# A change to a kernel

A Trainium2 kernel in raw Bass. Each change is traced through the code before it is run; then its result is given, and at the end why.

## The inputs

The reference program's inputs, by name, type and shape:

~~~text
x: float32 [2, 256, 256]
ctx_2048: float32 [2, 512, 256]
L0_attn_W_q: float32 [256, 256]
L0_attn_W_kv: float32 [256, 256]
L0_attn_W_o: float32 [256, 256]
L0_xattn_wq: float32 [256, 2048]
L0_xattn_wk: float32 [256, 512]
L0_xattn_wv: float32 [256, 512]
L0_xattn_wo: float32 [2048, 256]
L0_xattn_wk_ctx: float32 [256, 512]
L0_xattn_wv_ctx: float32 [256, 512]
L0_xattn_q_norm_w: float32 [128]
L0_xattn_k_norm_w: float32 [128]
L0_ffn_w_gate: float32 [1024, 256]
L0_ffn_w_up: float32 [1024, 256]
L0_ffn_w_down: float32 [256, 1024]
~~~

## The kernel

This version passes the check below. Parts that the changes do not touch are left out, as marked.

~~~python
from contextlib import ExitStack
import concourse.bass as bass
from concourse import mybir
F32 = mybir.dt.float32
F32R = mybir.dt.float32r
F16 = mybir.dt.float16
BF16 = mybir.dt.bfloat16
F8 = mybir.dt.float8e4
U32 = mybir.dt.uint32
I32 = mybir.dt.int32
ALU = mybir.AluOpType
ACT = mybir.ActivationFunctionType
AX = mybir.AxisListType
P = 128
B, L, D, T = 2, 256, 256, 512
SH, SD = 16, 16
NH, NKV, HD = 16, 4, 128
REP = NH // NKV
F = 1024
MXB = 32
TT = B * L // P
KD = D // P
CT = T // P
KT = CT + L // P
NG = B * NKV
W = 512
UNITS = [(kt, qb) for kt in range(KT) for qb in range(2) if kt < KT - 1 or qb == 1]
NU = len(UNITS)
PBUF, SBANKS, LAG = 4, 3, 2
VW = HD + 1
WSCALE = 256.0
RMS_EPS, LN_EPS = 1e-6, 1e-5
EXPONENT = 0x7F800000
LIMIT = 60.0
# ... lines 35 to 41 stand in the diff
        return i // CT, i % CT, False, 0
    return (i - B * CT) // 2, CT + (i - B * CT) % 2, True, (i - B * CT) % 2
def prologue_order():
    order = [("combine", 0), ("project", 0), ("project", 1), ("split", 0), ("root", 0), ("split", 1), ("project", 2),
             ("project", 3), ("unit", 0), ("unit", 1), ("split", 2), ("cumsum", 0), ("root", 1), ("kv_project", 0),
             ("product", 0), ("kv_scale", 0), ("spectrum_turn", 0), ("spectrum_turn", 1), ("unit", 2), ("unit", 3),
             ("kv_project", 1), ("attn_out", 0), ("attn_out", 1), ("norm", 0), ("norm", 1), ("kv_scale", 1),
             ("scale", 0), ("scale", 1), ("x1_turn", 0), ("x1_turn", 1),
             ("cumsum", 1), ("kv_turn", 0), ("kv_project", 2), ("product", 1), ("split", 3),
# ... lines 51 to 61 stand in the diff
            return ctx.enter_context(nc.sbuf_tensor(name, shape, dt))
        def sem(name):
            return ctx.enter_context(nc.semaphore(name))
        table = sb("table", [P, 3 * P], F32)
        ident, wqn, wkn = (table[:, m * P:(m + 1) * P] for m in range(3))
        ones = sb("ones", [P, P], F32)
# ... lines 68 to 74 stand in the diff
        norm_a = small[:, 36:164].rearrange("p (t c) -> p t c", t=TT)
        rms = small[:, 164:196].rearrange("p (i c) -> p i c", i=4)
# ... lines 77 to 85 stand in the diff
        x_tok = sb("x_tok", [P, TT, D], F32)
        x1 = sb("x1", [P, TT, D], F32)
        x1_pair = sb("x1_pair", [P, 2, KD, B * L], F16)
        w_down_t = sb("w_down_t", [P, F // P, D], BF16)
        w_gate_up_t = pair[:, 4:6].rearrange("p s c n -> p (s c n)").bitcast(BF16).rearrange("p (k n) -> p k n", k=KD)
# ... lines 91 to 93 left out
        rot_in = sb("rot_in", [P, 2, W], F32)
        rot_a = sb("rot_a", [P, 2, W], F32)
# ... lines 96 to 103 stand in the diff
        rope_in = scratch[:, 8192:8832]
        causal = rope_in[:, 0:P]
# ... lines 106 to 114 left out
        m_out = scratch[:, 6528:7296].rearrange("p (j n) -> p j n", j=3)
        tri = scratch[:, 7296:7424]
# ... lines 117 to 133 stand in the diff
        def o_place(qb, h):
            return (3 + qb, h) if h < 3 else (5, qb)
# ... lines 136 to 138 left out
        def half16(bank):
            return bank.bitcast(BF16)
        S = {n: sem(n) for n in (
            "d_table d_w_in d_xt d_dft d_w_ot d_idft_tri d_x d_out "
            "combine_out spec_out spec_turn_out k_out v_out k_high x1_high split_high exp_done norm_root "
# ... lines 144 to 150 stand in the diff
        ).split()}
        ring_in = [sem(f"ring_in{i}") for i in range(RING)]
        order = prologue_order()
        block = ctx.enter_context(nc.Block())
        def ring_arrived(eng, c):
            eng.wait_ge(ring_in[c % RING], 16 * (c // RING + 1))
# ... lines 157 to 173 left out
        def _(sp):
            sp.dma_start(w_in[:, 0], a["w_q"].rearrange("(t p) i -> p t i", p=P)).then_inc(S["d_w_in"], 16)
            sp.dma_start(w_in[:, 1], a["w_kv"].rearrange("(t p) i -> p t i", p=P)).then_inc(S["d_w_in"], 16)
            for c in range(CHUNKS):
                if c >= RING:
                    prev = c - RING
                    if prev < FFN:
                        sp.wait_ge(S["split_low"], prev + 1)
                    else:
                        sp.wait_ge(S["w_quantised"], prev - FFN + 1)
                src = chunk_source(c)
                sp.dma_start(ring[:, c % RING].rearrange("p (k n) -> p k n", k=src.shape[1]), src)\
# ... lines 186 to 192 stand in the diff
            pool.memset(ones[:], 1.0).then_inc(S["pool_consts"], 1)
            pool.memset(minus_half, -0.5).then_inc(S["pool_consts"], 1)
# ... lines 195 to 197 left out
            def ln_inverse():
                i = ln[0]
                ln[0] += 1
                var = mean_var[:, i % 2, 1:2]
                pool.wait_ge(S["ln_stats"], i + 1)
                pool.tensor_scalar(var, var, LN_EPS, None, ALU.add).then_inc(S["ln_var"], 1)
                pool.wait_ge(S["ln_var"], i + 1)
                pool.tensor_tensor(var, var, minus_half[:, 0:1], ALU.pow).then_inc(S["ln_inv"], 1)
            def rms_inverse(i, slot, k):
                pool.wait_ge(S[k + "_sum"], i + 1)
                pool.tensor_scalar(rms[:, slot, 0:4], rms_in[:, slot, :], 1.0 / HD, RMS_EPS * WSCALE ** 2,
                                   ALU.mult, ALU.add).then_inc(S[k + "_var"], 1)
# ... lines 210 to 215 stand in the diff
                if roped:
                    pool.tensor_tensor(rot_a[:, buf], rot_a[:, buf], rot_b[:, buf], ALU.add).then_inc(S[k + "_added"], 1)
                    pool.wait_ge(S[k + "_added"], roped)
                pool.wait_ge(S[k + "_inv"], i + 1)
                u = rot_a[:, buf].rearrange("p (h d) -> p h d", h=REP)
# ... lines 221 to 253 stand in the diff
            act.dma_start(xt, a["x_t"].rearrange("(k p) n -> p k n", p=P)).then_inc(S["d_xt"], 16)
            act.dma_start(w_ot, a["w_ot"].rearrange("(t p) n -> p t n", p=P)).then_inc(S["d_w_ot"], 16)
# ... lines 256 to 259 left out
            act.dma_start(x_tok[:], a["x"].rearrange("(t p) n -> p t n", p=P)).then_inc(S["d_x"], 16)
            def take_projection(i, k, bank, buf):
# ... lines 262 to 274 stand in the diff
                elif what == "project":
                    act.wait_ge(S["projected"], i + 1)
# ... lines 277 to 289 left out
                elif what == "kv_project":
                    b, kt, _, _ = item_place(i)
                    if i >= 2:
                        act.wait_ge(S["k_roped"], i - 1)
                    else:
                        act.wait_ge(S["norm_sum"], TT)
# ... lines 296 to 299 left out
                elif what == "kv_turn":
                    b, kt, _, _ = item_place(i)
                    act.wait_ge(S["k_turned"], i + 1)
                    act.copy(kt_h[:, b, :, kt * P:(kt + 1) * P], ps[:, 4 + i % 2].rearrange("p (g n) -> p g n", g=NKV))\
                        .then_inc(S["k_high"], 1)
                elif what == "x1_turn":
# ... lines 306 to 326 stand in the diff
                    act.wait_ge(S["pv_done"], u - PBUF + 1)
                act.activation(p_f[:, u % PBUF], scores_bank(u), ACT.Exp, bias=shift, scale=HD ** -0.5)\
                    .then_inc(S["exp_done"], 1)
            def o_high(n):
# ... lines 331 to 333 left out
                act.copy(o_pair[:, 0], ps[:, 6:8].rearrange("p c n -> p (c n)")).then_inc(S["o_high"], 1)
            def ffn_take(f):
                act.wait_ge(S["ffn_turned"], f + 1)
                src = half16(ps[:, 7])
                if f < 4:
                    act.copy(w_gate_up_t[:, :, f * W:(f + 1) * W], src.rearrange("p (k n) -> p k n", k=KD))\
                        .then_inc(S["ffn_turn_out"], 1)
# ... lines 341 to 368 stand in the diff
            def step(ins, name):
                count[name] = count.get(name, 0) + 1
                ins.then_inc(S[name], 1)
                dve.wait_ge(S[name], count[name])
            dve.wait_ge(S["d_table"], 32)
            swapped = [w.rearrange("p (c d) -> p c d", c=2)[:, ::-1, :] for w in (wqn, wkn)]
            for m, w in enumerate((wqn, wkn)):
                straight = w.rearrange("p (c d) -> p c d", c=2)
                for half in range(2):
                    dst = [rope[:, 2 * m + s, half * P:(half + 1) * P].rearrange("p (c d) -> p c d", c=2) for s in (0, 1)]
# ... lines 379 to 386 left out
            def split_low(c, high, scale):
                dst, h = pair[:, c, 1], pair[:, c, 0]
                ring_arrived(dve, c)
                if c < ACT_SPLITS:
                    dve.wait_ge(S["split_high"], high)
                else:
                    dve.wait_ge(S["split_high_p"], high)
                dve.scalar_tensor_tensor(out=dst, in0=ring[:, c % RING], scalar=scale, in1=h,
                                         op0=ALU.mult, op1=ALU.subtract).then_inc(S["split_low"], 1)
# ... lines 396 to 400 left out
                    step(dve.tensor_tensor(y, bank, src, ALU.add), "residual")
# ... lines 402 to 409 left out
            def layer_norm(src, bank, dst, y, done):
                norm_stats(src, bank, y)
                norm_scale(ln[0] - 1, src if bank is None else y, dst, done)
            def heads(v):
                return v.rearrange("p (h c d) -> p h c d", h=4, c=2)
            def rotate(i, k, slot, buf, table_row, half):
                dve.wait_ge(S[k + "_out"], i + 1)
                dve.tensor_reduce(rms_in[:, slot, :], squares[:, buf].rearrange("p (h d) -> p h d", h=4), AX.X, ALU.add)\
                    .then_inc(S[k + "_sum"], 1)
                src = heads(rot_in[:, buf])
                if table_row is None:
                    w = wkn.unsqueeze(1).broadcast_to([P, 4, HD])
                    dve.tensor_tensor(rot_a[:, buf].rearrange("p (h d) -> p h d", h=4),
                                      rot_in[:, buf].rearrange("p (h d) -> p h d", h=4), w, ALU.mult)\
                        .then_inc(S[k + "_roped"], 1)
                    return
                def row(r):
                    return rope[:, r, half * P:(half + 1) * P].rearrange("p (c d) -> p c d", c=2)\
                        .unsqueeze(1).broadcast_to([P, 4, 2, HD // 2])
                dve.tensor_tensor(heads(rot_a[:, buf]), src, row(table_row), ALU.mult)
                if k == "k" and i >= B * CT + 2:
# ... lines 431 to 444 stand in the diff
                                      squares[:, i % 2].rearrange("p (m a h s) -> p m h a s", m=4, a=2, h=8), AX.XY, ALU.add)\
# ... lines 446 to 482 left out
                elif what == "x1_turn":
                    dve.wait_ge(S["x1_high"], i + 1)
                    dve.tensor_tensor(x1_pair[:, 1, :, i * P:(i + 1) * P],
                                      ps[:, 6 + i % 2, 0:256].rearrange("p (k n) -> p k n", k=KD),
                                      x1_pair[:, 0, :, i * P:(i + 1) * P], ALU.subtract).then_inc(S["x1_low"], 1)
                elif what == "kv_scale":
                    _, _, seq, half = item_place(i)
                    if i >= 2:
                        dve.wait_ge(S["k_turned"], i - 1)
                    rotate(i, "k", i % 2, i % 2, 2 if seq else None, half)
                elif what == "kv_turn":
                    b, kt, _, _ = item_place(i)
# ... lines 495 to 512 stand in the diff
                    dve.wait_ge(S["o_turned"], n)
                for bank in (3, 4, 5):
# ... lines 515 to 517 left out
                    dst = o_tok[:, bank - 3, 0:3] if bank < 5 else o_tok[:, :, 3]
                    step(dve.reciprocal(inverse, o[:, :, HD]), "recip")
                    dve.tensor_tensor(dst, o[:, :, 0:HD], inverse.unsqueeze(2).broadcast_to([P, slots, HD]), ALU.mult)\
                        .then_inc(S["drained"], 1)
            def o_low(n):
                dve.wait_ge(S["o_high"], n + 1)
                dve.tensor_tensor(o_pair[:, 1], ps[:, 6:8].rearrange("p c n -> p (c n)"), o_pair[:, 0], ALU.subtract)\
                    .then_inc(S["o_low"], 1)
            def add_heads(n):
                b = n // NKV
                dve.wait_ge(S["wo_done"], n + 1)
                if n % NKV:
                    dve.wait_ge(S["attn_added"], n)
                res = x1[:, 2 * b:2 * b + 2].rearrange("p t n -> p (t n)")
                dve.scalar_tensor_tensor(out=res, in0=ps[:, 7], scalar=WSCALE ** -2, in1=res, op0=ALU.mult, op1=ALU.add)\
# ... lines 533 to 540 stand in the diff
                dve.tensor_scalar(inv.bitcast(I32), top.bitcast(I32), -1.0, float((254 + inv_exp) << 23), ALU.mult, ALU.add)
                step(dve.tensor_scalar(sc, top, scale, None, ALU.mult), name)
            def per_block(v, nb):
                return v[:, 0:nb].unsqueeze(2).broadcast_to([P, nb, MXB])
            def quantise_weight(f, part):
                c = FFN + f
                y = ring[:, c % RING]
# ... lines 548 to 620 stand in the diff
            def three(dst, lhs, rhs, start, stop):
                pe.matmul(dst, lhs[0], rhs[0], start=start, stop=False)
                pe.matmul(dst, lhs[0], rhs[1], start=False, stop=False)
# ... lines 624 to 629 stand in the diff
                    pe.wait_ge(S["d_dft"], 16)
                    for it in range(KD):
# ... lines 632 to 665 left out
                elif what == "spectrum_turn":
                    bank, half = 6 + i % 2, i % 2
# ... lines 668 to 690 left out
                elif what == "kv_project":
                    b, kt, seq, half = item_place(i)
# ... lines 693 to 698 left out
                    for m, name in enumerate(("k_projected", "v_projected")):
                        if m == 1 and i >= 2:
                            pe.wait_ge(S["v_out"], i - 1)
                        for k in range(KD):
                            if seq:
                                t0 = (2 * b + half) * P
# ... lines 705 to 709 left out
                elif what == "kv_turn":
                    if i >= 2:
                        pe.wait_ge(S["k_low"], i - 1)
                    pe.wait_ge(S["k_scaled"], i + 1)
# ... lines 714 to 736 stand in the diff
                if u >= SBANKS:
                    pe.wait_ge(S["exp_done"], u - SBANKS + 1)
                elif u == 0:
                    pe.wait_ge(S["k_out"], ITEMS)
                    pe.wait_ge(S["v_out"], ITEMS)
                if u % NU == 0:
                    pe.wait_ge(S["q_low"], 2 * n + 2)
                    pe.wait_ge(S["k_low"], ITEMS)
# ... lines 745 to 750 left out
                last.then_inc(S["scored"], 1)
# ... lines 752 to 774 left out
            def project_heads(n):
                g = n % NKV
                take(7)
                pe.wait_ge(S["o_low"], n + 1)
                pe.wait_ge(S["split_low"], WO + g + 1)
                for qb in range(2):
                    for h in range(REP):
                        cols = slice(qb * W + h * P, qb * W + (h + 1) * P)
# ... lines 783 to 786 left out
            def ffn_turn(f):
                take(7)
                pe.wait_ge(S["w_quantised"], f + 1)
                bank = half16(ps[:, 7])
                for t in range(8):
                    src = ((t % 4) * 256 + (t // 4) * P) if f < 4 else t * P
# ... lines 793 to 801 stand in the diff
                    scores(u)
                    if n + 1 < NG and t == 2:
                        q_project(2 * (n + 1) + 1)
                    if u >= LAG:
# ... lines 806 to 852 stand in the diff
    causal = np.where(i[:, None] > i[None, :], np.float32(-1e30), np.float32(0)).astype(np.float32)
# ... lines 854 to 864 left out
    inv = [np.cos(w) / SD, np.where(k == 0, (-1.0) ** t, -np.cos(w)) / SD, -np.sin(w) / SD]
# ... lines 866 to 872 left out
def kernel(**inputs):
# ... lines 874 to 877 left out
    ident, rope, dft, idft, tri = _tables(np)
    norm = [np.broadcast_to(g[f"L0_xattn_{n}_norm_w"], (P, HD)) for n in "qk"]
# ... lines 880 to 894 left out
~~~

## The check

Each version is built for the chip and then run in the instruction-level simulator with its race detector on. The run must end, and the outputs must be finite and agree with the reference within bounds. A version can fail by a data race, a semaphore race, a deadlock, NaN or inf, wrong values, a read of memory that it has not written, or a refusal by the build. The simulator fills memory that was never written with NaN and refuses most reads of bytes that still belong to an earlier tile.

## Change 1, to the kernel above

~~~diff
--- before.py
+++ after.py
@@ -35,7 +35,7 @@
 CTX0, WKC, WVC, CTX1, WK, WV, WQ, WO, FFN = 0, 1, 2, 3, 4, 5, 6, 10, 14
 CHUNKS = 20
 RING = 3
-ACT_SPLITS = 4
+ACT_SPLITS = WQ + 2
 ITEMS = B * CT + TT
 def item_place(i):
     if i < B * CT:
@@ -51,11 +51,33 @@
              ("spectrum_turn", 2), ("spectrum_turn", 3), ("kv_scale", 2), ("kv_turn", 1), ("kv_project", 3), ("attn_out", 2), ("attn_out", 3),
              ("kv_scale", 3), ("norm", 2), ("norm", 3), ("kv_turn", 2), ("kv_project", 4), ("scale", 2), ("scale", 3),
              ("kv_scale", 4), ("x1_turn", 2), ("x1_turn", 3)]
-    for c, i in zip((4, 5, 6, 7, 8, 9, None), range(5, ITEMS)):
+    for c, i in zip((4, 5, 6, 7) + (None,) * 4, range(5, ITEMS + 2)):
+        if i < ITEMS:
+            order += [("kv_project", i), ("kv_turn", i - 2), ("kv_scale", i)]
+        else:
+            order += [("q_project", i - ITEMS), ("kv_turn", i - 2), ("q_scale", i - ITEMS)]
         if c is not None:
             order.append(("split", c))
-        order += [("kv_project", i), ("kv_turn", i - 2), ("kv_scale", i)]
-    return order + [("kv_turn", ITEMS - 2), ("kv_turn", ITEMS - 1)]
+    return order + [("q_turn", 0), ("q_turn", 1)]
+SPLIT_AT = dict(zip((0, 2, 5, 6, 8, 10), range(ACT_SPLITS, FFN)))
+QUANTISE_AT = {(1 + k // 6, (0, 4, 5, 7, 8, 10)[k % 6]): divmod(k, 4) for k in range(24)}
+FFN_TURN_AT = {(1, 10): 0, (2, 10): 1, (3, 0): 2, (3, 10): 3, (4, 10): 4, (5, 0): 5}
+FFN_AT = {
+    (4, 9): [("norm", 0, 0, 0)], (4, 10): [("quantise_x", 0, 0, 0)],
+    (5, 0): [("norm", 1, 0, 0)], (5, 1): [("quantise_x", 1, 0, 0)],
+    (5, 3): [("turn_x", 0, 0, 6)], (5, 4): [("gate_up", 0, 0, 7)], (5, 10): [("gate_up", 0, 1, 7)],
+    (6, 0): [("gate_up", 0, 2, 6)], (6, 3): [("gate_up", 0, 3, 6)], (6, 4): [("turn_x", 1, 0, 7)],
+    (6, 5): [("silu", 0, 0, 0)], (6, 7): [("quantise_i", 0, 0, 0)], (6, 10): [("turn_i", 0, 0, 7)],
+    (7, 0): [("down", 0, 0, 6)], (7, 1): [("gate_up", 1, 0, 7), ("finish", 0, 0, 6)], (7, 2): [("gate_up", 1, 1, 6)],
+    (7, 3): [("gate_up", 1, 2, 7)], (7, 4): [("gate_up", 1, 3, 6)],
+    (7, 5): [("silu", 1, 0, 0)], (7, 7): [("quantise_i", 1, 0, 0)], (7, 9): [("turn_i", 1, 0, 6)], (7, 10): [("down", 1, 0, 6), ("finish", 1, 0, 6)],
+}
+FFN_LAST = [("norm", 2, 0, 0), ("norm", 3, 0, 0), ("quantise_x", 2, 0, 0), ("turn_x", 2, 0, 4), ("quantise_x", 3, 0, 0)]
+FFN_LAST += [("gate_up", 2, c, c) for c in range(4)]
+FFN_LAST += [("silu", 2, 0, 0), ("turn_x", 3, 0, 3)]
+FFN_LAST += [("gate_up", 3, c, 4 + c) for c in range(4)]
+FFN_LAST += [("silu", 3, 0, 4), ("quantise_i", 2, 0, 0), ("turn_i", 2, 0, 0), ("down", 2, 0, 1), ("quantise_i", 3, 0, 4),
+             ("finish", 2, 0, 1), ("turn_i", 3, 0, 2), ("down", 3, 0, 3), ("finish", 3, 0, 3)]
 def decoder_layer(nc, a, out):
     with ExitStack() as ctx:
         def sb(name, shape, dt):
@@ -68,7 +90,7 @@
         ident_b = sb("ident_b", [P, P], BF16)
         causal_b = sb("causal_b", [P, P], BF16)
         rope = sb("rope", [P, 4, 256], F32)
-        small = sb("small", [P, 352], F32)
+        small = sb("small", [P, 448], F32)
         shift = small[:, 0:1]
         bound = small[:, 1:4]
         minus_half = small[:, 4:8]
@@ -77,9 +99,8 @@
         stats = small[:, 196:208].rearrange("p (i c) -> p i c", i=2)
         mean_var = small[:, 208:212].rearrange("p (i c) -> p i c", i=2)
         rowsum = small[:, 212:220]
-        block_max = small[:, 228:260]
-        block_inv = small[:, 260:292]
-        block_scale = small[:, 292:324]
+        block_w = [small[:, o:o + 32] for o in (228, 260, 292)]
+        block_a = [small[:, o:o + 32] for o in (352, 384, 416)]
         rms_in = small[:, 324:340].rearrange("p (i c) -> p i c", i=4)
         ring = sb("ring", [P, RING, 1024], F32)
         pair = sb("pair", [P, FFN, 2, 1024], F16)
@@ -96,8 +117,8 @@
         rot_b = sb("rot_b", [P, 2, W], F32)
         squares = sb("squares", [P, 2, W], F32)
         o_pair = sb("o_pair", [P, 2, 1024], F16)
-        scratch = sb("scratch", [P, 10752], F32)
-        tail = scratch[:, 5120:10752]
+        scratch = sb("scratch", [P, 11008], F32)
+        tail = scratch[:, 5120:11008]
         p_f = scratch[:, 0:PBUF * W].rearrange("p (i n) -> p i n", i=PBUF)
         o_tok = scratch[:, 2048:3072].rearrange("p (q h d) -> p q h d", q=2, h=REP)
         qt = scratch[:, 3072:5120].bitcast(F16).rearrange("p (i c n) -> p i c n", i=2, c=2)
@@ -117,17 +138,17 @@
         prod = scratch[:, 0:1024].rearrange("p (h n) -> p h n", h=2)
         prod_t = scratch[:, 1024:1792].rearrange("p (i j n) -> p i j n", i=2, j=3)
         y_ln = scratch[:, 7424:7936].rearrange("p (i n) -> p i n", i=2)
-        silu = tail[:, 0:1024]
-        inter = tail[:, 1024:2048]
+        silu = (tail[:, 0:1024], ring[:, 0])
+        up = tail[:, 1024:2048]
         y8 = tail[:, 2048:2304].bitcast(F8)
         clipped = tail[:, 2304:2816].bitcast(BF16)
-        iq = tail[:, 2816:3328].bitcast(BF16)
-        xq_t = tail[:, 3328:3456].bitcast(BF16).rearrange("p (k n) -> p k n", k=KD)
-        iq_t = tail[:, 3456:3968].bitcast(BF16).rearrange("p (k n) -> p k n", k=F // P)
-        result = tail[:, 3968:4992].rearrange("p (t n) -> p t n", t=TT)
-        y_tail = tail[:, 4992:5504].rearrange("p (i n) -> p i n", i=2)
-        w_unit = sb("w_unit", [P, 1024], F32)
-        w_quant = w_unit[:, 0:512].bitcast(BF16)
+        iq = tail[:, 2816:3840].bitcast(BF16).rearrange("p (i n) -> p i n", i=2)
+        iq_t = tail[:, 3840:4864].bitcast(BF16).rearrange("p (i k n) -> p i k n", i=2, k=F // P)
+        xq = tail[:, 4864:5120].bitcast(BF16).rearrange("p (i n) -> p i n", i=2)
+        xq_t = tail[:, 5120:5376].bitcast(BF16).rearrange("p (i k n) -> p i k n", i=2, k=KD)
+        y_tail = tail[:, 5376:5888].rearrange("p (i n) -> p i n", i=2)
+        w_unit = pair[:, WKC].rearrange("p s n -> p (s n)").bitcast(F32)
+        w_quant = pair[:, CTX0, 0].bitcast(BF16)
         ps = ctx.enter_context(nc.psum_tensor("ps", [P, 8, W], F32))
         def scores_bank(u):
             return ps[:, u % SBANKS]
@@ -144,7 +165,7 @@
             "q_out q_high o_high ffn_turn_out silu_done xq_out iq_out "
             "consts const_step split_low norm_sum norm_inv unit_done product_step product_done residual ln_stats ln_step normed "
             "k_sum k_roped k_low x1_low q_sum q_roped q_low recip drained "
-            "o_low attn_added mx_step w_quantised x_quant_step x_quantised gated i_quantised y_done "
+            "o_low attn_added mx_step w_quantised x_quant_step x_quantised gated gate_up_copied i_quantised y_done "
             "pool_consts split_high_p ln_var ln_inv k_var k_inv k_added k_scaled q_var q_inv q_added q_scaled "
             "combined projected cumsummed spec_turned attn_out_done k_projected v_projected k_turned x1_turned "
             "scored pv_done q_projected q_turned o_turned wo_done ffn_turned xq_turned gate_up_done iq_turned down_done"
@@ -186,7 +207,7 @@
                     .then_inc(ring_in[c % RING], 16)
             for tt in range(TT):
                 sp.wait_ge(S["y_done"], tt + 1)
-                sp.dma_start(out.rearrange("(t p) n -> p t n", p=P)[:, tt, :], result[:, tt, :]).then_inc(S["d_out"], 16)
+                sp.dma_start(out.rearrange("(t p) n -> p t n", p=P)[:, tt, :], x1[:, tt, :]).then_inc(S["d_out"], 16)
             sp.wait_ge(S["d_out"], 16 * TT)
         @block.gpsimd
         def _(pool):
@@ -210,6 +231,8 @@
                 pool.wait_ge(S[k + "_var"], i + 1)
                 pool.tensor_tensor(rms[:, slot, 0:4], rms[:, slot, 0:4], minus_half, ALU.pow)\
                     .then_inc(S[k + "_inv"], 1)
+            def q_half(j):
+                scale_heads(j, 2 + j % 2, "q", j % 2, j + 1)
             def scale_heads(i, slot, k, buf, roped):
                 rms_inverse(i, slot, k)
                 pool.wait_ge(S[k + "_roped"], i + 1)
@@ -221,33 +244,30 @@
                 pool.tensor_tensor(u, u, rms[:, slot, 0:4].unsqueeze(2).broadcast_to([P, 4, HD]), ALU.mult)\
                     .then_inc(S[k + "_scaled"], 1)
             for what, i in order:
-                if what == "split" and i >= ACT_SPLITS:
-                    ring_arrived(pool, i)
-                    pool.tensor_scalar(pair[:, i, 0], ring[:, i % RING], WSCALE, 0.0, ALU.mult, ALU.add)\
-                        .then_inc(S["split_high_p"], 1)
-                elif what == "norm":
+                if what == "norm":
                     ln_inverse()
                 elif what == "kv_scale":
                     _, _, seq, _ = item_place(i)
                     scale_heads(i, i % 2, "k", i % 2, i - B * CT + 1 if seq else 0)
-            def q_half(j):
-                scale_heads(j, 2 + j % 2, "q", j % 2, j + 1)
-            q_half(0)
-            q_half(1)
-            def wo_high(g):
-                c = WO + g
+                elif what == "q_scale":
+                    q_half(i)
+            def split_high(c):
                 ring_arrived(pool, c)
                 pool.tensor_scalar(pair[:, c, 0], ring[:, c % RING], WSCALE, 0.0, ALU.mult, ALU.add)\
                     .then_inc(S["split_high_p"], 1)
+            def ffn(what, tt, c, bank):
+                if what in ("norm", "finish"):
+                    ln_inverse()
             for n in range(NG):
-                if n + 1 < NG:
-                    q_half(2 * (n + 1))
-                    q_half(2 * (n + 1) + 1)
-                if n == 0:
-                    for g in range(NKV):
-                        wo_high(g)
-            for tt in range(2 * TT):
-                ln_inverse()
+                for t in range(NU):
+                    if n + 1 < NG and t in (3, 4):
+                        q_half(2 * (n + 1) + t - 3)
+                    if n == 0 and t in SPLIT_AT:
+                        split_high(SPLIT_AT[t])
+                    for step in FFN_AT.get((n, t), ()):
+                        ffn(*step)
+            for step in FFN_LAST:
+                ffn(*step)
         @block.scalar
         def _(act):
             act.dma_start(dft, a["dft"]).then_inc(S["d_dft"], 16)
@@ -262,13 +282,25 @@
                 act.wait_ge(S[k + "_projected"], i + 1)
                 act.copy(rot_in[:, buf], bank)
                 act.activation(squares[:, buf], bank, ACT.Square).then_inc(S[k + "_out"], 1)
+            def q_take(j):
+                if j >= 2:
+                    act.wait_ge(S["q_roped"], j - 1)
+                else:
+                    act.wait_ge(S["k_roped"], ITEMS + j - 1)
+                take_projection(j, "q", ps[:, 6 + j % 2], j % 2)
+            def q_high(j):
+                n, half = j // 2, j % 2
+                act.wait_ge(S["q_turned"], j + 1)
+                if n >= 2:
+                    act.wait_ge(S["scored"], (n - 1) * NU)
+                act.copy(qt[:, n % 2, 0, half * W:(half + 1) * W], ps[:, 6]).then_inc(S["q_high"], 1)
             for what, i in order:
                 if what == "combine":
                     for s in range(4):
                         act.wait_ge(S["combined"], s + 1)
                         dst = (w_spec[:, 0], w_spec[:, 1], m_out[:, 0:2].rearrange("p j n -> p (j n)"), m_out[:, 2])[s]
                         act.copy(dst, ps[:, 6 + s % 2, 0:dst.shape[-1]]).then_inc(S["combine_out"], 1)
-                elif what == "split" and i < ACT_SPLITS:
+                elif what == "split":
                     ring_arrived(act, i)
                     act.activation(pair[:, i, 0], ring[:, i % RING], ACT.Copy,
                                    scale=1.0 if i in (CTX0, CTX1) else WSCALE).then_inc(S["split_high"], 1)
@@ -306,21 +338,10 @@
                     act.wait_ge(S["x1_turned"], i + 1)
                     act.copy(x1_pair[:, 0, :, i * P:(i + 1) * P], ps[:, 6 + i % 2, 0:256].rearrange("p (k n) -> p k n", k=KD))\
                         .then_inc(S["x1_high"], 1)
-            def q_take(j):
-                if j >= 2:
-                    act.wait_ge(S["q_roped"], j - 1)
-                else:
-                    act.wait_ge(S["k_roped"], ITEMS)
-                take_projection(j, "q", ps[:, 6 + j % 2], j % 2)
-            def q_high(j):
-                n, half = j // 2, j % 2
-                act.wait_ge(S["q_turned"], j + 1)
-                if n >= 2:
-                    act.wait_ge(S["scored"], (n - 1) * NU)
-                act.copy(qt[:, n % 2, 0, half * W:(half + 1) * W], ps[:, 6]).then_inc(S["q_high"], 1)
-            for j in range(2):
-                q_take(j)
-                q_high(j)
+                elif what == "q_project":
+                    q_take(i)
+                elif what == "q_turn":
+                    q_high(i)
             def probs(u):
                 act.wait_ge(S["scored"], u + 1)
                 if u >= PBUF:
@@ -341,28 +362,45 @@
                 else:
                     act.copy(w_down_t[:, :, (f - 4) * P:(f - 3) * P], src.rearrange("p (k n) -> p k n", k=F // P))\
                         .then_inc(S["ffn_turn_out"], 1)
+            def ffn(what, tt, c, bank):
+                if what == "turn_x":
+                    act.wait_ge(S["xq_turned"], tt + 1)
+                    if tt >= 2:
+                        act.wait_ge(S["gate_up_done"], 4 * (tt - 1))
+                    act.copy(xq_t[:, tt % 2].rearrange("p k n -> p (k n)"), half16(ps[:, bank])[:, 0:256])\
+                        .then_inc(S["xq_out"], 1)
+                elif what == "silu":
+                    gate = silu[tt % 2]
+                    if tt < 2:
+                        act.wait_ge(S["gate_up_copied"], 4 * (tt + 1))
+                        act.activation(gate, gate, ACT.Silu).then_inc(S["silu_done"], 1)
+                    else:
+                        act.wait_ge(S["gate_up_done"], 4 * (tt + 1))
+                        act.wait_ge(S["i_quantised"], tt - 1)
+                        act.activation(gate.rearrange("p (c n) -> p c n", c=4), ps[:, bank:bank + 4, 0:256], ACT.Silu)\
+                            .then_inc(S["silu_done"], 1)
+                elif what == "turn_i":
+                    act.wait_ge(S["iq_turned"], tt + 1)
+                    if tt >= 2:
+                        act.wait_ge(S["down_done"], tt - 1)
+                    act.copy(iq_t[:, tt % 2].rearrange("p k n -> p (k n)"), half16(ps[:, bank])).then_inc(S["iq_out"], 1)
             act.wait_ge(S["consts"], 1)
             for n in range(NG):
                 for t in range(NU):
                     probs(n * NU + t)
                     if n + 1 < NG and t in (2, 3):
                         q_take(2 * (n + 1) + t - 2)
-                    if n >= 1 and t == 5:
+                    if n >= 1 and t == 6:
                         o_high(n - 1)
                     if n + 1 < NG and t in (7, 9):
                         q_high(2 * (n + 1) + (t - 7) // 2)
-                    if 1 <= n <= 6 and t == 0:
-                        ffn_take(n - 1)
+                    if (n, t) in FFN_TURN_AT:
+                        ffn_take(FFN_TURN_AT[n, t])
+                    for step in FFN_AT.get((n, t), ()):
+                        ffn(*step)
             o_high(NG - 1)
-            for tt in range(TT):
-                act.wait_ge(S["xq_turned"], tt + 1)
-                act.copy(xq_t.rearrange("p k n -> p (k n)"), half16(ps[:, 6])[:, 0:256]).then_inc(S["xq_out"], 1)
-                act.wait_ge(S["gate_up_done"], tt + 1)
-                if tt >= 1:
-                    act.wait_ge(S["gated"], tt)
-                act.activation(silu, ps[:, 0:2].rearrange("p c n -> p (c n)"), ACT.Silu).then_inc(S["silu_done"], 1)
-                act.wait_ge(S["iq_turned"], tt + 1)
-                act.copy(iq_t.rearrange("p k n -> p (k n)"), half16(ps[:, 4])).then_inc(S["iq_out"], 1)
+            for step in FFN_LAST:
+                ffn(*step)
         @block.vector
         def _(dve):
             count = {}
@@ -431,14 +469,26 @@
                     dve.wait_ge(S["k_added"], i - B * CT - 1)
                 elif k == "q":
                     if i < 2:
-                        dve.wait_ge(S["k_added"], TT)
+                        dve.wait_ge(S["k_added"], TT + i - 1)
                     else:
                         dve.wait_ge(S["q_added"], i - 1)
                 dve.tensor_tensor(heads(rot_b[:, buf]), src[:, :, ::-1, :], row(table_row + 1), ALU.mult)\
                     .then_inc(S[k + "_roped"], 1)
+            def q_rotate(j):
+                if j >= 2:
+                    dve.wait_ge(S["q_turned"], j - 1)
+                else:
+                    dve.wait_ge(S["k_turned"], ITEMS + j - 1)
+                rotate(j, "q", 2 + j % 2, j % 2, 0, j % 2)
+            def q_low(j):
+                n, half = j // 2, j % 2
+                dve.wait_ge(S["q_high"], j + 1)
+                cols = slice(half * W, (half + 1) * W)
+                dve.tensor_tensor(qt[:, n % 2, 1, cols], ps[:, 6], qt[:, n % 2, 0, cols], ALU.subtract)\
+                    .then_inc(S["q_low"], 1)
             for what, i in order:
                 if what == "split":
-                    split_low(i, i + 1 if i < ACT_SPLITS else i - ACT_SPLITS + 1, 1.0 if i in (CTX0, CTX1) else WSCALE)
+                    split_low(i, i + 1, 1.0 if i in (CTX0, CTX1) else WSCALE)
                 elif what == "project":
                     dve.wait_ge(S["spec_out"], i + 1)
                     dve.tensor_reduce(norm_a[:, i].rearrange("p (m h) -> p m h", m=4),
@@ -495,18 +545,10 @@
                     dve.wait_ge(S["k_high"], i + 1)
                     dve.tensor_tensor(kt_l[:, b, :, kt * P:(kt + 1) * P], ps[:, 4 + i % 2].rearrange("p (g n) -> p g n", g=NKV),
                                       kt_h[:, b, :, kt * P:(kt + 1) * P], ALU.subtract).then_inc(S["k_low"], 1)
-            def q_rotate(j):
-                if j >= 2:
-                    dve.wait_ge(S["q_turned"], j - 1)
-                else:
-                    dve.wait_ge(S["k_turned"], ITEMS)
-                rotate(j, "q", 2 + j % 2, j % 2, 0, j % 2)
-            def q_low(j):
-                n, half = j // 2, j % 2
-                dve.wait_ge(S["q_high"], j + 1)
-                cols = slice(half * W, (half + 1) * W)
-                dve.tensor_tensor(qt[:, n % 2, 1, cols], ps[:, 6], qt[:, n % 2, 0, cols], ALU.subtract)\
-                    .then_inc(S["q_low"], 1)
+                elif what == "q_scale":
+                    q_rotate(i)
+                elif what == "q_turn":
+                    q_low(i)
             def drain(n):
                 dve.wait_ge(S["pv_done"], (n + 1) * NU)
                 if n >= 1:
@@ -533,8 +575,8 @@
                     .then_inc(S["attn_added"], 1)
             def blocks(v):
                 return v.rearrange("p (n e) -> p n e", e=MXB)
-            def block_exponents(src, nb, name, inv_exp, scale):
-                top, inv, sc = block_max[:, 0:nb], block_inv[:, 0:nb], block_scale[:, 0:nb]
+            def block_exponents(block, src, nb, name, inv_exp, scale):
+                top, inv, sc = (v[:, 0:nb] for v in block)
                 step(dve.tensor_reduce(top, blocks(src), AX.X, ALU.max, apply_absolute_value=True), name)
                 step(dve.tensor_scalar(top, top, 2.0 ** -100, None, ALU.max), name)
                 step(dve.tensor_scalar(top.bitcast(U32), top.bitcast(U32), EXPONENT, None, ALU.bitwise_and), name)
@@ -548,73 +590,82 @@
                 name = "mx_step"
                 if part == 0:
                     ring_arrived(dve, c)
-                    block_exponents(y, 32, name, 2, 0.25)
-                    step(dve.tensor_tensor(blocks(y), blocks(y), per_block(block_inv, 32), ALU.mult), name)
+                    block_exponents(block_w, y, 32, name, 2, 0.25)
+                    step(dve.tensor_tensor(blocks(y), blocks(y), per_block(block_w[1], 32), ALU.mult), name)
                 elif part == 1:
-                    if f >= 1:
-                        dve.wait_ge(S["ffn_turned"], f)
                     step(dve.tensor_scalar(w_unit[:].bitcast(U32), y.bitcast(U32), EXPONENT, None, ALU.bitwise_and), name)
                     step(dve.tensor_scalar(w_unit[:], w_unit[:], 1.0, 1.5 * 2.0 ** 22, ALU.max, ALU.mult), name)
                 elif part == 2:
                     step(dve.tensor_tensor(y, y, w_unit[:], ALU.add), name)
                     step(dve.tensor_tensor(y, y, w_unit[:], ALU.subtract), name)
                 else:
+                    if f >= 1:
+                        dve.wait_ge(S["ffn_turned"], f)
                     step(dve.tensor_scalar(y, y, 6.0, -6.0, ALU.min, ALU.max), name)
-                    dve.tensor_tensor(blocks(w_quant), blocks(y), per_block(block_scale, 32), ALU.mult)\
+                    dve.tensor_tensor(blocks(w_quant), blocks(y), per_block(block_w[2], 32), ALU.mult)\
                         .then_inc(S["w_quantised"], 1)
             def quantise_activation(src, n, dst, done):
                 nb, name = n // MXB, "x_quant_step"
-                block_exponents(src, nb, name, -4, 16.0)
-                step(dve.tensor_tensor(blocks(y8[:, 0:n]), blocks(src), per_block(block_inv, nb), ALU.mult, saturate=False), name)
+                block_exponents(block_a, src, nb, name, -4, 16.0)
+                step(dve.tensor_tensor(blocks(y8[:, 0:n]), blocks(src), per_block(block_a[1], nb), ALU.mult, saturate=False), name)
                 step(dve.tensor_scalar(clipped[:, 0:n], y8[:, 0:n], 7.5 / 64, -7.5 / 64, ALU.min, ALU.max), name)
-                dve.tensor_tensor(blocks(dst), blocks(clipped[:, 0:n]), per_block(block_scale, nb), ALU.mult)\
+                dve.tensor_tensor(blocks(dst), blocks(clipped[:, 0:n]), per_block(block_a[2], nb), ALU.mult)\
                     .then_inc(S[done], 1)
-            for j in range(2):
-                q_rotate(j)
-                q_low(j)
+            def ffn(what, tt, c, bank):
+                if what == "norm":
+                    dve.wait_ge(S["attn_added"], (tt // 2 + 1) * NKV)
+                    layer_norm(x1[:, tt], None, x_tok[:, tt], None, "normed")
+                elif what == "quantise_x":
+                    dve.wait_ge(S["normed"], TT + tt + 1)
+                    if tt >= 2:
+                        dve.wait_ge(S["xq_turned"], tt - 1)
+                    quantise_activation(x_tok[:, tt], D, xq[:, tt % 2], "x_quantised")
+                elif what == "gate_up" and tt < 2:
+                    dve.wait_ge(S["gate_up_done"], 4 * tt + c + 1)
+                    for dst, part in ((silu[tt % 2], 0), (up, 1)):
+                        last = dve.tensor_copy(dst[:, c * 256:(c + 1) * 256], ps[:, bank, part * 256:(part + 1) * 256])
+                    last.then_inc(S["gate_up_copied"], 1)
+                elif what == "quantise_i":
+                    dve.wait_ge(S["silu_done"], tt + 1)
+                    gate = silu[tt % 2]
+                    if tt < 2:
+                        dve.wait_ge(S["gate_up_copied"], 4 * (tt + 1))
+                        step(dve.tensor_tensor(gate, gate, up, ALU.mult), "gated")
+                    else:
+                        dve.wait_ge(S["iq_turned"], tt - 1)
+                        inter = gate.rearrange("p (c n) -> p c n", c=4)
+                        step(dve.tensor_tensor(inter, inter, ps[:, bank:bank + 4, 256:512], ALU.mult), "gated")
+                    quantise_activation(gate, F, iq[:, tt % 2], "i_quantised")
+                elif what == "finish":
+                    dve.wait_ge(S["down_done"], tt + 1)
+                    layer_norm(x_tok[:, tt], ps[:, bank, 0:256], x1[:, tt], y_tail[:, tt % 2], "y_done")
             for n in range(NG):
                 for t in range(NU):
                     if n >= 1 and t == 2:
                         drain(n - 1)
                     if n + 1 < NG and t in (3, 4):
                         q_rotate(2 * (n + 1) + t - 3)
-                    if n >= 1 and t == 5:
+                    if n >= 1 and t == 6:
                         o_low(n - 1)
-                    if n < 6 and t in (0, 6, 8, 10):
-                        quantise_weight(n, (0, 6, 8, 10).index(t)) if n else None
-                    if n == 0 and t in (5, 6, 7, 8):
-                        split_low(WO + t - 5, WO + t - 5 - ACT_SPLITS + 1, WSCALE)
-                    if n >= 1 and t == 8:
+                    if (n, t) in QUANTISE_AT:
+                        quantise_weight(*QUANTISE_AT[n, t])
+                    if n == 0 and t in SPLIT_AT:
+                        split_low(SPLIT_AT[t], SPLIT_AT[t] - ACT_SPLITS + 1, WSCALE)
+                    if n >= 1 and t == 9:
                         add_heads(n - 1)
                     if n + 1 < NG and t in (7, 9):
                         q_low(2 * (n + 1) + (t - 7) // 2)
-                if n == 0:
-                    for part in range(4):
-                        quantise_weight(0, part)
+                    for job in FFN_AT.get((n, t), ()):
+                        ffn(*job)
             n = NG - 1
             drain(n)
             o_low(n)
             add_heads(n)
-            xq = iq[:, 0:256]
-            for tt in range(TT):
-                if tt % 2 == 0:
-                    dve.wait_ge(S["attn_added"], (tt // 2 + 1) * NKV)
-                layer_norm(x1[:, tt], None, x_tok[:, tt], None, "normed")
-                dve.wait_ge(S["normed"], TT + tt + 1)
-                if tt >= 1:
-                    dve.wait_ge(S["iq_turned"], tt)
-                quantise_activation(x_tok[:, tt], D, xq, "x_quantised")
-                dve.wait_ge(S["silu_done"], tt + 1)
-                if tt >= 1:
-                    dve.wait_ge(S["i_quantised"], tt)
-                step(dve.tensor_tensor(inter, silu, ps[:, 2:4].rearrange("p c n -> p (c n)"), ALU.mult), "gated")
-                dve.wait_ge(S["xq_turned"], tt + 1)
-                quantise_activation(inter, F, iq, "i_quantised")
-                dve.wait_ge(S["down_done"], tt + 1)
-                layer_norm(x_tok[:, tt], ps[:, 5, 0:256], result[:, tt], y_tail[:, tt % 2], "y_done")
+            for job in FFN_LAST:
+                ffn(*job)
         @block.tensor
         def _(pe):
-            free = {6: None, 7: None}
+            free = {bank: None for bank in range(8)}
             def take(bank):
                 if free[bank] is not None:
                     pe.wait_ge(S[free[bank][0]], free[bank][1])
@@ -624,6 +675,23 @@
                 return pe.matmul(dst, lhs[1], rhs[0], start=False, stop=stop)
             def chunk(slot, k):
                 return [pair[:, slot, s, k * W:(k + 1) * W] for s in (0, 1)]
+            def q_project(j):
+                n, half = j // 2, j % 2
+                b, g = divmod(n, NKV)
+                take(6 + j % 2)
+                pe.wait_ge(S["split_low"], WQ + g + 1)
+                t0 = (2 * b + half) * P
+                for k in range(KD):
+                    last = three(ps[:, 6 + j % 2], [x1_pair[:, s, k, t0:t0 + P] for s in (0, 1)], chunk(WQ + g, k), k == 0, k == KD - 1)
+                last.then_inc(S["q_projected"], 1)
+                free[6 + j % 2] = ("q_out", j + 1)
+            def q_turn(j):
+                take(6)
+                pe.wait_ge(S["q_scaled"], j + 1)
+                for h in range(REP):
+                    last = pe.transpose(ps[:, 6, h * P:(h + 1) * P], rot_a[:, j % 2, h * P:(h + 1) * P], ident)
+                last.then_inc(S["q_turned"], 1)
+                free[6] = ("q_low", j + 1)
             for what, i in order:
                 if what == "combine":
                     pe.wait_ge(S["d_w_in"], 32)
@@ -714,23 +782,10 @@
                     for g in range(NKV):
                         last = pe.transpose(ps[:, 4 + i % 2, g * P:(g + 1) * P], rot_a[:, i % 2, g * P:(g + 1) * P], ident)
                     last.then_inc(S["k_turned"], 1)
-            def q_project(j):
-                n, half = j // 2, j % 2
-                b, g = divmod(n, NKV)
-                take(6 + j % 2)
-                pe.wait_ge(S["split_low"], WQ + g + 1)
-                t0 = (2 * b + half) * P
-                for k in range(KD):
-                    last = three(ps[:, 6 + j % 2], [x1_pair[:, s, k, t0:t0 + P] for s in (0, 1)], chunk(WQ + g, k), k == 0, k == KD - 1)
-                last.then_inc(S["q_projected"], 1)
-                free[6 + j % 2] = ("q_out", j + 1)
-            def q_turn(j):
-                take(6)
-                pe.wait_ge(S["q_scaled"], j + 1)
-                for h in range(REP):
-                    last = pe.transpose(ps[:, 6, h * P:(h + 1) * P], rot_a[:, j % 2, h * P:(h + 1) * P], ident)
-                last.then_inc(S["q_turned"], 1)
-                free[6] = ("q_low", j + 1)
+                elif what == "q_project":
+                    q_project(i)
+                elif what == "q_turn":
+                    q_turn(i)
             def scores(u):
                 n, (kt, qb) = u // NU, UNITS[u % NU]
                 b, g = divmod(n, NKV)
@@ -793,9 +848,39 @@
                     last = pe.transpose(bank[:, t * P:(t + 1) * P], w_quant[:, src:src + P], ident_b[:])
                 last.then_inc(S["ffn_turned"], 1)
                 free[7] = ("ffn_turn_out", f + 1)
-            for j in range(2):
-                q_project(j)
-                q_turn(j)
+            def ffn(what, tt, c, bank):
+                if what == "turn_x":
+                    take(bank)
+                    pe.wait_ge(S["x_quantised"], tt + 1)
+                    for k in range(KD):
+                        last = pe.transpose(half16(ps[:, bank])[:, k * P:(k + 1) * P], xq[:, tt % 2, k * P:(k + 1) * P], ident_b[:])
+                    last.then_inc(S["xq_turned"], 1)
+                    free[bank] = ("xq_out", tt + 1)
+                elif what == "gate_up":
+                    take(bank)
+                    pe.wait_ge(S["xq_out"], tt + 1)
+                    pe.wait_ge(S["ffn_turn_out"], 4)
+                    for k in range(KD):
+                        columns = w_gate_up_t[:, k].rearrange("p (m n) -> p m n", m=2)[:, :, c * 256:(c + 1) * 256]
+                        last = pe.matmul(ps[:, bank].rearrange("p (m n) -> p m n", m=2), xq_t[:, tt % 2, k], columns,
+                                         start=(k == 0), stop=(k == KD - 1))
+                    last.then_inc(S["gate_up_done"], 1)
+                    free[bank] = ("gate_up_copied", 4 * tt + c + 1) if tt < 2 else ("gated", tt + 1)
+                elif what == "turn_i":
+                    take(bank)
+                    pe.wait_ge(S["i_quantised"], tt + 1)
+                    for k in range(F // P):
+                        last = pe.transpose(half16(ps[:, bank])[:, k * P:(k + 1) * P], iq[:, tt % 2, k * P:(k + 1) * P], ident_b[:])
+                    last.then_inc(S["iq_turned"], 1)
+                    free[bank] = ("iq_out", tt + 1)
+                elif what == "down":
+                    take(bank)
+                    pe.wait_ge(S["iq_out"], tt + 1)
+                    pe.wait_ge(S["ffn_turn_out"], 6)
+                    for k in range(F // P):
+                        last = pe.matmul(ps[:, bank, 0:256], iq_t[:, tt % 2, k], w_down_t[:, k], start=(k == 0), stop=(k == F // P - 1))
+                    last.then_inc(S["down_done"], 1)
+                    free[bank] = ("residual", TT + tt + 1)
             for n in range(NG):
                 for t in range(NU):
                     u = n * NU + t
@@ -806,47 +891,24 @@
                         values(u - LAG)
                     if n + 1 < NG and t == 1:
                         q_project(2 * (n + 1))
-                    if n >= 1 and t == 4:
+                    if n >= 1 and t == 5:
                         o_turn(n - 1)
-                    if n >= 1 and t == 6:
+                    if n >= 1 and t == 7:
                         project_heads(n - 1)
                     if n + 1 < NG and t in (6, 8):
                         q_turn(2 * (n + 1) + (t - 6) // 2)
-                    if 1 <= n <= 6 and t == 0:
-                        ffn_turn(n - 1)
+                    if (n, t) in FFN_TURN_AT:
+                        ffn_turn(FFN_TURN_AT[n, t])
+                    for step in FFN_AT.get((n, t), ()):
+                        ffn(*step)
             for u in range(NG * NU - LAG, NG * NU):
                 values(u)
             o_turn(NG - 1)
             project_heads(NG - 1)
-            for tt in range(TT):
-                pe.wait_ge(S["x_quantised"], tt + 1)
-                take(6)
-                for k in range(KD):
-                    last = pe.transpose(half16(ps[:, 6])[:, k * P:(k + 1) * P], iq[:, k * P:(k + 1) * P], ident_b[:])
-                last.then_inc(S["xq_turned"], 1)
-                free[6] = ("xq_out", tt + 1)
-                pe.wait_ge(S["xq_out"], tt + 1)
-                if tt == 0:
-                    pe.wait_ge(S["ffn_turn_out"], 6)
-                    pe.wait_ge(S["exp_done"], NG * NU)
-                else:
-                    pe.wait_ge(S["gated"], tt)
-                for c in range(4):
-                    for k in range(KD):
-                        last = pe.matmul(ps[:, c], xq_t[:, k], w_gate_up_t[:, k, c * W:(c + 1) * W], start=(k == 0), stop=(k == KD - 1))
-                last.then_inc(S["gate_up_done"], 1)
-                pe.wait_ge(S["i_quantised"], tt + 1)
-                if tt == 0:
-                    pe.wait_ge(S["drained"], 3 * NG)
-                for k in range(F // P):
-                    last = pe.transpose(half16(ps[:, 4])[:, k * P:(k + 1) * P], iq[:, k * P:(k + 1) * P], ident_b[:])
-                last.then_inc(S["iq_turned"], 1)
-                pe.wait_ge(S["iq_out"], tt + 1)
-                if tt >= 1:
-                    pe.wait_ge(S["y_done"], tt)
-                for k in range(F // P):
-                    last = pe.matmul(ps[:, 5, 0:256], iq_t[:, k], w_down_t[:, k], start=(k == 0), stop=(k == F // P - 1))
-                last.then_inc(S["down_done"], 1)
+            for bank in range(6):
+                free[bank] = ("exp_done", NG * NU) if bank < SBANKS else ("drained", 3 * NG)
+            for step in FFN_LAST:
+                ffn(*step)
 def _tables(np):
     i = np.arange(P)
     ident = np.eye(P, dtype=np.float32)
~~~

### Trace

1. The diff, in order.
 - `ACT_SPLITS` goes from 4 to `WQ + 2` = 8.
 - The tail of `prologue_order()` is rebuilt: the zip now carries kv items and the two q halves, and the return line ends with `("q_turn", 0), ("q_turn", 1)`.
 - New tables: `SPLIT_AT`, `QUANTISE_AT`, `FFN_TURN_AT`, `FFN_AT`, `FFN_LAST`.
 - `small` grows to 448 floats and `block_*` become `block_w`/`block_a`. `scratch` grows by 256 floats. `w_unit` and `w_quant` move into `pair`.
 - Semaphore `gate_up_copied` is added. Output now leaves from `x1`.
 - Pool: splits in the order go away, `q_scale` enters, and splits 8 to 13 are placed by `SPLIT_AT`.
 - ACT: `split` covers every chunk in the order, and `q_project`/`q_turn` enter it.
 - DVE: `q_scale`/`q_turn` enter the order, and the FFN becomes jobs.
 - PE: the same for `q_project`/`q_turn`, with `free` over 8 banks and FFN jobs.

2. Constants. `CT = T // P` = 4, `TT` = 4, and `ITEMS = B * CT + TT` = 12. `KT` = 6. `UNITS` has 6·2 − 1 = 11 entries, so `NU` = 11 and t runs 0 to 10. The old zip paired seven entries with `range(5, ITEMS)` = 5..11, also seven. That agrees with `ITEMS` = 12.

3. The new zip: `zip((4, 5, 6, 7) + (None,) * 4, range(5, ITEMS + 2))`. The first operand has 4 + 4 = 8 elements. The second is range(5, 14) = 5..13, nine elements. Python's zip stops at the shorter, so i takes 5, 6, 7, 8, 9, 10, 11, 12 only. By hand:
 - i = 5: kv_project 5, kv_turn 3, kv_scale 5, split 4.
 - i = 8: kv_project 8, kv_turn 6, kv_scale 8, split 7.
 - i = 11: kv_project 11, kv_turn 9, kv_scale 11.
 - i = 12: q_project 0, kv_turn 10, q_scale 0.
 - i = 13 would give q_project 1, kv_turn 11, q_scale 1, and it is not reached.
 Then the return line adds q_turn 0 and q_turn 1. Does any other printed part of the order supply the three missing jobs? The literal list prints kv_turn 0, 1 and 2 and no q entries. The old return line added kv_turn 10 and 11 and is removed. The old `for j in range(2)` blocks on PE, ACT and DVE, and Pool's `q_half(0)`, `q_half(1)`, are also removed. Nothing supplies them.

4. Does the prologue reach q_turn at all? Splits first: seq item 8 needs chunks `WK` = 4 and `WV` = 5. Their splits follow kv items 5 and 6, ahead of kv_project 8 in every engine's order. ACT runs the high half and DVE runs `split_low(i, i + 1, ...)`, waiting on `split_high` ≥ i + 1. Chunks 0 to 7 occur in the order once each and ascending, so the counts match. The ring refill for chunk c waits `split_low` ≥ c − 2, which these splits raise. This part closes.

5. q half 0. PE `q_project(0)` waits `split_low` ≥ 7, met by splits 0 to 6. ACT `q_take(0)` waits `k_roped` ≥ `ITEMS + 0 - 1` = 11, met when item 10 is rotated. `rot_in[0]` was last read by item 10, since 10 % 2 = 0, so the lower threshold protects the right buffer. DVE `q_rotate(0)` waits `k_turned` ≥ 11, which kv_turn 10 supplies just before. In `rotate`, `k_added` ≥ 3 is met by items 8, 9 and 10, the last user of `rot_b[0]` being item 10. Pool `q_half(0)` then raises `q_scaled` to 1. PE `q_turn(0)` passes, followed by `q_high(0)` on ACT and `q_low(0)` on DVE. No race or stall shows here.

6. q half 1. PE `q_turn(1)` does `take(6)`, met by `q_low` = 1, then `pe.wait_ge(S["q_scaled"], j + 1)` with j = 1, needing 2. Who raises `q_scaled` to 2? Only Pool's `scale_heads(..., "q", ...)` through `q_half`. Its order holds q_scale 0 only, so the next call is in the unit loop: `q_half(2 * (n + 1) + t - 3)` at n = 0, t = 3, which is `q_half(2)`.

7. Can `q_half(2)` unblock PE? Before it Pool does `split_high(8)` and `split_high(9)`, waiting only for ring chunks whose slots were freed by `split_low` of chunks 5 and 6, so these pass. Then `rms_inverse` waits `pool.wait_ge(S[k + "_sum"], i + 1)` = `q_sum` ≥ 3. `q_sum` is raised on DVE inside `rotate(..., "q", ...)`, once so far. DVE's order ends with q_turn 1: `dve.wait_ge(S["q_high"], j + 1)` = 2. ACT's order ends with q_turn 1: `act.wait_ge(S["q_turned"], j + 1)` = 2, which is what PE would raise after its own wait. So PE waits for Pool, Pool for DVE, DVE for ACT and ACT for PE. SP only feeds chunks and later waits on `y_done`. The cycle has no exit on any schedule.

8. A second consequence stands behind the first: even past q_turn 1, `scores(0)` waits `pe.wait_ge(S["k_low"], ITEMS)` = 12, while kv_turn supplies items 0 to 10 only, so `k_low` stops at 11.

9. Could the build refuse first? `w_unit` is `pair[:, WKC]`, 2·1024 fp16 seen as 1024 fp32. `w_quant` is 1024 fp16 seen as bf16, so the widths match the 1024 columns of `y`. The largest view in the new `tail` ends at 5888, and 5120 + 5888 = 11008 is the size of `scratch`. Memory shrinks: `w_unit`'s 4096 bytes go, while 1024 + 384 bytes come. One semaphore is added, against the 256 on the core, of which some are reserved. New jobs on Pool are SBUF-only. In `ffn`, `ps[:, bank].rearrange(...)` is 512 fp32 columns, one bank, which fits the skill's limit for a matmul output. On DVE the loops use `job`, so the helper `step` is not shadowed. `block_exponents` has a parameter `block` local to it. Nothing here stops a build.

10. Could a race come earlier? Among the changed accesses ahead of the stall are the ACT splits and q half 0, covered in steps 4 and 5. DVE's `split_low` follows `split_high` by semaphore. Pool's writes of `pair[:, 8, 0]` and `pair[:, 9, 0]` go to slots with no reader yet. The FFN aliases (`w_unit` over chunk `WKC`, `silu[1]` over `ring[:, 0]`, output from `x1`) are first touched after the prologue, which DVE and PE never leave. Their ordering is therefore not decisive. Some prologue lines are left out, but they are not needed for the count in step 3.

11. Weighing: the zip of eight against nine drops q_project 1, kv_turn 11 and q_scale 1, while q_turn 1 remains. PE, ACT, DVE and Pool stop on `q_scaled` ≥ 2, `q_turned` ≥ 2, `q_high` ≥ 2 and `q_sum` ≥ 3. This is certain on every schedule and precedes all the FFN rework. The forecast is a deadlock at the end of the prologue.

Verdict before the run: it deadlocks (chance of passing: 2 in 100).

### Result

The version deadlocked.

~~~text
DeadlockException: Deadlock detected!
simulate(): machine quiescent with 18 timeline(s) still parked — deadlock:
  Core 0: PL waits for DVE, DVE waits for ACT, ACT waits for PE, PE waits for PL.
  Core 0: PL is stuck at I-228 (TensorScalarPtr, kernel.py:229): q_sum (Sem141) is 1 and must be >= 3. DVE I-1221 (TensorReduce, kernel.py:455) would add 1, but comes 6 instructions after I-1212, where DVE is stuck; 13 more instructions wou
~~~

## Trying a fix

Step 3 found this fault: eight elements zipped with nine lose q_scale 1. Step 7's cycle is the message's: DVE stands at I-1212, so PL at I-228 sees q_sum 1, not 3. The message is cut after "13 more instructions wou". A fifth None restores item 13.

~~~diff
--- before.py
+++ after.py
@@ -52,5 +52,5 @@
              ("kv_scale", 3), ("norm", 2), ("norm", 3), ("kv_turn", 2), ("kv_project", 4), ("scale", 2), ("scale", 3),
              ("kv_scale", 4), ("x1_turn", 2), ("x1_turn", 3)]
-    for c, i in zip((4, 5, 6, 7) + (None,) * 4, range(5, ITEMS + 2)):
+    for c, i in zip((4, 5, 6, 7) + (None,) * 5, range(5, ITEMS + 2)):
         if i < ITEMS:
             order += [("kv_project", i), ("kv_turn", i - 2), ("kv_scale", i)]
~~~

Nine elements now meet range(5, 14), so q_project 1, kv_turn 11 and q_scale 1 enter every engine's order. Then q_scaled reaches 2 and k_low reaches 12, which opens q_turn 1 and scores(0). The patch takes no memory. The risk is the FFN schedule and its aliases, which no run has reached; their printed waits and bank takes seem to close, but left-out lines remain. Chance of passing: 84 in 100.

The patched version passed the check.

The run confirms that the nine-element zip removes the cycle of waits and that the FFN schedule behind it passes the check; the patched version was not run on a chip. The patch cures the fault and gives up neither an overlap nor a part of the change. "every engine's order" is too wide: SP never walks `order`; its loops are `for c in range(CHUNKS):` and `for tt in range(TT):`. The risk seen in left-out lines was a guess, and no fault showed there.

## Why change 1 failed

The rule that decides is Python's: zip stops at its shorter operand and reports nothing. Before the change both operands had seven elements, the old return line added `("kv_turn", ITEMS - 1)`, and `for j in range(2)` on PE, ACT and DVE, with Pool's two `q_half` calls, ran both q halves outside the list. A chip would stop too; the Trainium skill's guide to debugging hangs names unsatisfiable semaphore waits as a cause.

The trace in hindsight. The forecast was right. Step 3 decided it by counting the zip, and steps 6 and 7 followed the cycle; these three hold. Step 1's summary, that the zip carries "the two q halves", is wrong as the code stands, and step 3 corrects it: half 1 is dropped.

Step 8's second fault, `k_low` stopping at 11, has the same cause and is gone in the patched version. Step 10 touched left-out lines without leaning on them; the order that step 3 counts is printed whole. The passing run settles, for the check only, the FFN aliases and layout that no earlier run had reached.

To carry over. When per-engine queues are generated from one zipped work list, count both zip operands and confirm that every consuming job, such as each `q_turn`, has its producing job, in the list or outside it, queued where it can run before the consumer's wait has ended.
